# A change to a kernel

A Trainium2 kernel in raw Bass. Each change is traced through the code before it is run; then its result is given, and at the end why.

## The inputs

From the reference program:

~~~python
kernel_name = 'mk_gnn_preln_d1_gnn_r32_4bff94'
_drawn_inputs = setup_inputs
def setup_inputs(seed: int=0):
    np.random.seed(seed)
    _w = jnp.asarray
    def _rec_inputs():
        import jax
        import jax.numpy as jnp
        _gk = jax.random.key(seed)
        x = -1.686e-05 + 1 * jax.random.normal(jax.random.fold_in(_gk, 1), (3125, 160), jnp.float32)
        _s = jax.random.randint(jax.random.fold_in(_gk, 2), (25000,), 0, 3125, jnp.int32)
        _d = jax.random.randint(jax.random.fold_in(_gk, 3), (25000,), 0, 3125, jnp.int32)
        _loop = jnp.arange(3125, dtype=jnp.int32)
        src = jnp.concatenate([_s, _d, _loop])
        dst = jnp.concatenate([_d, _s, _loop])
        _o = jnp.argsort(dst, stable=True)
        src = src[_o]
        dst = dst[_o]
        edge_attr_4 = -0.000107899 + 1.00008 * jax.random.normal(jax.random.fold_in(_gk, 11), (53125, 4), jnp.float32)
        edge_attr_8 = jax.random.uniform(jax.random.fold_in(_gk, 12), (53125, 8), jnp.float32, 0.0, 1)
        return (x, src, dst, edge_attr_4, edge_attr_8)
    x, src, dst, edge_attr_4, edge_attr_8 = _rec_inputs()
    def _L0_gnn_setup():
        import jax, jax.numpy as jnp
        import numpy as np
        N = 50000
        E = 25000
        MUL0 = 64
        MUL1 = 32
        NB = 8
        HID = 64
        WNUM = MUL0 + MUL0 + MUL1 + MUL1
        D_IN = MUL0 + 3 * MUL1
        AVG_DEG = E / N
        key = jax.random.key(seed)
        ks = jax.random.split(key, 16)
        p = lambda i, s: jax.random.normal(ks[i], s, jnp.float32)
        return {'node_features': p(0, (N, D_IN)), 'edge_sh': p(1, (E, 4)), 'edge_embed': jax.random.uniform(ks[2], (E, NB), jnp.float32), 'W1_s': p(3, (MUL0, MUL0)), 'W1_v': p(4, (MUL1, MUL1)), 'fc_w1': p(5, (NB, HID)), 'fc_b1': jnp.zeros((HID,), jnp.float32), 'fc_w2': p(6, (HID, WNUM)) * 0.1, 'fc_b2': jnp.zeros((WNUM,), jnp.float32), 'W2_s': p(7, (96, 96)), 'W2_v': p(8, (96, MUL1)), 'Wsc_s': p(9, (MUL0, 96)), 'Wsc_v': p(10, (MUL1, MUL1)), 'edge_index': jax.random.randint(ks[11], (2, E), 0, N)}
    _L0_gnn_all = _L0_gnn_setup()
    _L0_gnn_in = {k: v for k, v in _L0_gnn_all.items() if k in ('W1_s', 'W1_v', 'fc_w1', 'fc_b1', 'fc_w2', 'fc_b2', 'W2_s', 'W2_v', 'Wsc_s', 'Wsc_v')}
    del _L0_gnn_all
    return {'x': x, 'src': src, 'dst': dst, 'edge_attr_4': edge_attr_4, 'edge_attr_8': edge_attr_8, 'L0_gnn_W1_s': _L0_gnn_in['W1_s'], 'L0_gnn_W1_v': _L0_gnn_in['W1_v'], 'L0_gnn_fc_w1': _L0_gnn_in['fc_w1'], 'L0_gnn_fc_b1': _L0_gnn_in['fc_b1'], 'L0_gnn_fc_w2': _L0_gnn_in['fc_w2'], 'L0_gnn_fc_b2': _L0_gnn_in['fc_b2'], 'L0_gnn_W2_s': _L0_gnn_in['W2_s'], 'L0_gnn_W2_v': _L0_gnn_in['W2_v'], 'L0_gnn_Wsc_s': _L0_gnn_in['Wsc_s'], 'L0_gnn_Wsc_v': _L0_gnn_in['Wsc_v']}
def setup_inputs(seed=0):
    import zlib
    import numpy as np
    out = dict(_drawn_inputs(seed))
    spreads = {'L0_gnn_fc_b1': (0.0, 0.1), 'L0_gnn_fc_b2': (0.0, 0.1)}
    factors = {}
    for name, (base, spread) in spreads.items():
        noise = np.random.default_rng([zlib.crc32(name.encode()), seed]).standard_normal(out[name].shape)
        drawn = base * np.exp(spread * noise) if base else spread * noise
        out[name] = jnp.asarray(drawn.astype(out[name].dtype))
    for name, factor in factors.items():
        out[name] = (out[name] * factor).astype(out[name].dtype)
    return out
~~~

## The kernel

This version passes the check below. Parts that the changes do not touch are left out, as marked.

~~~python
from contextlib import ExitStack
import concourse.bass as bass
from concourse import mybir
F32 = mybir.dt.float32
I32 = mybir.dt.int32
ALU = mybir.AluOpType
ACT = mybir.ActivationFunctionType
AX = mybir.AxisListType
N = 3125
E = 53125
D = 160
S0, V0, NC = 64, 32, 3
VD = V0 * NC
NB, HID, WN = 8, 64, 192
TE = 128
QT = 4
NQ = -(-E // (TE * QT))
NT = NQ * QT
EP = NT * TE
SLOTS = 4
NI = NQ // SLOTS
WIN = 16
AC = 4
NTN = 125
NN = N // NTN
WIDE = 112
G = 5
NG = NN // G
LEAD = 3
EPS = 1e-5
ZEROS, ZERO_DMA, ZERO_POOL = 2048, 6144, 9300
WARM_NODES = 17
PC = 320
assert NI * SLOTS == NQ and NN * NTN == N and NG * G == NN and NI - LEAD == NN - 2
def build(nc, x, src_t, dst_t, dst_q, sh_t, emb_t, w1s, w1v, fc1, fb1, fc2, fb2, w2s, w2v, wscs, wscv, out):
    ctx = ExitStack()
    with ctx:
        def sb(name, shape, dt=F32):
            return ctx.enter_context(nc.sbuf_tensor(name, shape, dt))
        def sem(name):
            return ctx.enter_context(nc.semaphore(name))
        x_flat = sb("x_sb", [NTN, NN * D])
        z_flat = sb("z_sb", [NTN, NN * D])
        hT_flat = sb("hT", [VD, NN * 2 * NTN])
        x_sb = x_flat.rearrange("p (t d) -> p t d", d=D)
        z_sb = z_flat.rearrange("p (t d) -> p t d", d=D)
        hT = hT_flat.rearrange("p (t a n) -> p t a n", a=2, n=NTN)
        wo_v = sb("wo_v", [VD, V0])
        wo_s = sb("wo_s", [128, 96])
        w_s = sb("w_s", [VD, S0 + 96])
        w_own = sb("w_own", [VD, NC, V0])
        fc1_sb = sb("fc1_sb", [32 + 2 * NB, 2 * HID])
        emb = sb("emb", [32 + 2 * NB, SLOTS, TE])
        fb1_sb = sb("fb1_sb", [2 * HID, 1])
        fc2_sb = sb("fc2_sb", [2 * HID, WN])
        fb2_sb = sb("fb2_sb", [128, WN])
        hid = sb("hid", [128, 2, 2, TE])
        src_sb = sb("src_sb", [128, NT], I32)
        dstrel = sb("dstrel", [128, NT + QT])
        sh_sb = sb("sh_sb", [128, NT + QT, 4])
        iota = sb("iota", [128, WIN])
        M = sb("M", [128, QT, WIN])
        S = sb("S", [128, 2, QT, WIN, 4])
        base = sb("base", [1, NT])
        base_i = sb("base_i", [1, NT], I32)
        widest_i = sb("widest_i", [1, 1], I32)
        agg = sb("agg", [128, (N + WIN) * AC])
        ps = ctx.enter_context(nc.psum_tensor("ps", [128, 8, 512], F32))
        table = nc.dram_tensor("table", [N, D], F32, kind="Internal").ap()
        dmin_d = nc.dram_tensor("dmin_d", [NQ, QT], F32, kind="Internal").ap()
        spread_d = nc.dram_tensor("spread_d", [NQ, QT], F32, kind="Internal").ap()
        agg_v = agg[:, 0:N * AC].rearrange("p (n c) -> p n c", c=AC)
        xv = x.rearrange("(t p) d -> p t d", p=NTN)
        tablev = table.rearrange("(t p) d -> p t d", p=NTN)
        def vec(ap):
            return ap.rearrange("p (m c) -> p c m", c=NC)
        tmp = ctx.enter_context(ExitStack())
        def sbt(name, shape, dt=F32):
            return tmp.enter_context(nc.sbuf_tensor(name, shape, dt))
# ... lines 80 to 104 left out
        s_pz, s_ident, s_iota, s_agg, s_zero, s_clear, s_cact = (
            sem("s_" + n) for n in ("pz", "ident", "iota", "agg", "zero", "clear", "cact"))
# ... lines 107 to 114 left out
            (w_v_in[:, 1, :], wscv.unsqueeze(1).broadcast_to([V0, NC, V0])),
        ]
        other_loads = [
            (fc1_sb[g:g + NB, 0:HID], fc1) for g in (0, 32)] + [(fc1_sb[g + NB:g + 2 * NB, HID:], fc1) for g in (0, 32)] + [
            (fb1_sb[0:HID, :], fb1), (fb1_sb[HID:, :], fb1), (fc2_sb[0:HID, :], fc2), (fc2_sb[HID:, :], fc2),
            (fb2_sb[:, :], fb2.broadcast_to([128, WN])),
            (wo_v[:, :], w2v), (wo_s[0:S0, :], w2s[0:S0, :]), (wo_s[96:128, :], w2s[S0:96, :]),
        ]
        stores = [(0, 6, 3), (6, 12, 6), (12, 18, 9), (18, 22, 11), (22, NN, 13)]
        TABLE_IN = 32 * len(stores)
        def hT_ps(t):
            return ps[0:VD, t % 4, 0:2 * NTN].rearrange("p (a n) -> p a n", a=2)
        def prod_ps(t):
            return ps[0:NTN, 4 + (t // 2) % 4, 256 * (t % 2):256 * (t % 2) + S0 + 128]
        def pair_ps(k):
            return ps[0:NTN, 4 + k % 4, :].rearrange("p (t d) -> p t d", d=256)[:, :, 0:D]
        with nc.Block() as block:
            @block.sync
            def _(sp):
                for g in range(NG):
                    for lo, hi in ((0, WIDE), (WIDE, NTN)):
                        sp.dma_start(x_sb[lo:hi, g * G:g * G + G, :], xv[lo:hi, g * G:g * G + G, :]).then_inc(s_x[g], 16)
                sp.dma_start(dq[:, :, :], dst_q).then_inc(s_dq, 16)
                sp.dma_start(src_sb[:, :], src_t).then_inc(s_idx, 16)
                sp.dma_start(dst_sb[:, :], dst_t).then_inc(s_idx, 16)
                sp.dma_start(sh_sb[:, :, :], sh_t).then_inc(s_idx, 16)
                sp.wait_ge(s_agg, 1)
                for lo in range(0, ZERO_DMA, ZEROS):
                    sp.dma_start(agg[:, lo:lo + ZEROS], zeros[:, :]).then_inc(s_clear, 16)
                sp.wait_ge(s_oz, 1)
                for dst, w in other_loads:
                    sp.dma_start(dst, w).then_inc(s_wo, 16)
                for t0, t1, pairs in stores:
                    sp.wait_ge(s_sb, pairs)
                    for lo, hi in ((0, WIDE), (WIDE, NTN)):
                        sp.dma_start(tablev[lo:hi, t0:t1, :], prod[lo:hi, t0:t1, :]).then_inc(s_tabw, 16)
            @block.gpsimd
            def _(pool):
                nc.gpsimd.memset(ident[:, :], 0.0).then_inc(s_ident, 1)
                pool.wait_ge(s_ident, 1)
                nc.gpsimd.affine_select(out=ident[:, :], in_=ident[:, :], compare_op=ALU.not_equal, fill=1.0, base=0,
                                        pattern=[[-1, 128]], channel_multiplier=1).then_inc(s_ident, 1)
                nc.gpsimd.iota(qrow[:, :], pattern=[[0, 1]], base=0, channel_multiplier=NTN,
                               allow_small_or_imprecise_dtypes=True).then_inc(s_iota, 1)
                nc.gpsimd.memset(fc1_sb[:, :], 0.0)
                nc.gpsimd.memset(wo_s[:, :], 0.0).then_inc(s_oz, 1)
                nc.gpsimd.memset(dstrel[:, NT:], 0.0)
                nc.gpsimd.iota(iota[:, :], pattern=[[1, WIN]], base=0, channel_multiplier=0,
                               allow_small_or_imprecise_dtypes=True).then_inc(s_iota, 1)
                nc.gpsimd.memset(zeros[:, :], 0.0).then_inc(s_agg, 1)
                pool.wait_ge(s_mm, 1)
                nc.gpsimd.dma_start(dmin_d, dmin[:, :]).then_inc(s_mmout, 16)
                nc.gpsimd.dma_start(spread_d, spread[:, :]).then_inc(s_mmout, 16)
                pool.wait_ge(s_mmout, 32)
                flat = dmin_d.rearrange("q t -> (q t)").unsqueeze(0)
                nc.gpsimd.dma_start(minb[:, :], flat.broadcast_to([128, NT])).then_inc(s_mmb, 16)
                nc.gpsimd.dma_start(base[:, :], flat).then_inc(s_mmb, 16)
                nc.gpsimd.dma_start(spreadrow[:, :], spread_d.rearrange("q t -> (q t)").unsqueeze(0)).then_inc(
                    s_mmb, 16)
                pool.wait_ge(s_spread, 1)
                nc.gpsimd.memset(agg[:, ZERO_DMA:ZERO_POOL], 0.0).then_inc(s_agg, 1)
                pool.wait_ge(s_iota, 2)
                pool.wait_ge(s_agg, 2)
# ... lines 178 to 191 left out
                def h_columns(t):
                    act.wait_ge(s_hT, t + 1)
                    nc.scalar.activation(hT[:, t, :, :], hT_ps(t), ACT.Relu).then_inc(s_hTsb, 1)
                def products(k):
                    t1 = min(2 * k + 2, NN)
                    act.wait_ge(s_prod, t1)
                    nc.scalar.copy(prod[:, 2 * k:t1, :], pair_ps(k)[:, 0:t1 - 2 * k, :]).then_inc(s_sb, 1)
                def clear(lo, hi):
                    nc.scalar.copy(agg[:, lo:hi], zero[:, 0:1].broadcast_to([128, hi - lo])).then_inc(s_cact, 1)
                def std(g):
                    act.wait_ge(s_stat, g + 1)
                    sl = slice(g * G, g * G + G)
                    nc.scalar.activation(rstd[:, sl], meanvar[:, sl, 1], ACT.Sqrt, bias=eps[:, 0:1]).then_inc(s_std, 1)
# ... lines 205 to 216 left out
            def _(dve):
                chain = [0]
                def link(ins):
                    chain[0] += 1
                    ins.then_inc(s_dve, 1)
                    dve.wait_ge(s_dve, chain[0])
                def tile_stats(g):
                    dve.wait_ge(s_x[g], 32)
                    for t in range(g * G, g * G + G):
                        nc.vector.bn_stats(stats[:, t, :], x_sb[:, t, :]).then_inc(s_tstat, 1)
                def mean_and_variance(g):
                    dve.wait_ge(s_tstat, g * G + G)
                    for t in range(g * G, g * G + G):
                        ins = nc.vector.bn_aggr(meanvar[:, t, :], stats[:, t, :])
                    ins.then_inc(s_stat, 1)
                def scale_and_bias(g):
                    sl = slice(g * G, g * G + G)
                    dve.wait_ge(s_std, g + 1)
                    link(nc.vector.reciprocal(rstd[:, sl], rstd[:, sl]))
                    nc.vector.scalar_tensor_tensor(nmr[:, sl], meanvar[:, sl, 0], -1.0, rstd[:, sl],
                                                   ALU.mult, ALU.mult).then_inc(s_rstd, 1)
                    dve.wait_ge(s_rstd, g + 1)
                def normalised(g):
                    for t in range(g * G, g * G + G):
                        nc.vector.tensor_scalar(z_sb[:, t, :], x_sb[:, t, :], rstd[:, t:t + 1], nmr[:, t:t + 1],
                                                ALU.mult, ALU.add).then_inc(s_z, 1)
                def minima():
                    dve.wait_ge(s_dq, 16)
                    dve.wait_ge(s_iota, 1)
                    nc.vector.tensor_reduce(dmax[:, :], dq[:, :, :], AX.X, ALU.max)
                    link(nc.vector.tensor_reduce(dmin[:, :], dq[:, :, :], AX.X, ALU.min))
                    link(nc.vector.scalar_tensor_tensor(early[:, :], dmin[:, :], -float(SLOTS),
                                                        qrow[:, :].broadcast_to([NQ, QT]), ALU.mult, ALU.add))
                    nc.vector.tensor_tensor(spread[:, :], dmax[:, :], dmin[:, :], ALU.subtract)
                    link(nc.vector.tensor_scalar(early[:, :], early[:, :], float(NTN * (SLOTS * (LEAD - 1) - 2)), float(WIN),
                                                 ALU.is_gt, ALU.mult))
                    nc.vector.tensor_tensor(spread[:, :], spread[:, :], early[:, :], ALU.add).then_inc(s_mm, 1)
                def output_weights():
                    dve.wait_ge(s_wo, 16 * len(other_loads))
                    dve.wait_ge(s_wn, 16 * len(node_loads))
                    nc.vector.tensor_tensor(w_own[:, :, :], w_v_in[:, 1, :].unsqueeze(1).broadcast_to([VD, NC, V0]),
                                            own_c[:, :].unsqueeze(2).broadcast_to([VD, NC, V0]), ALU.mult)
                    for ap, k in ((wo_v[:, :], c), (wo_s[0:96, :], c), (wo_s[96:128, :], c * 3.0 ** -0.5)):
                        nc.vector.tensor_scalar_mul(ap, ap, k)
                def windows():
                    dve.wait_ge(s_idx, 48)
                    dve.wait_ge(s_mmb, 48)
                    link(nc.vector.scalar_tensor_tensor(dstrel[:, 0:NT], dst_sb[:, :], float(WIN), minb[:, :],
                                                        ALU.add, ALU.subtract))
                    nc.vector.tensor_scalar_add(base[:, :], base[:, :], -float(WIN))
                    link(nc.vector.tensor_reduce(widest[:, :], spreadrow[:, :], AX.X, ALU.max))
                    nc.vector.tensor_scalar_add(widest_i[:, :], widest[:, :], 1.0).then_inc(s_spread, 1)
                    dve.wait_ge(s_spread, 1)
                nc.vector.memset(zero[:, :], 0.0).then_inc(s_zero, 1)
                nc.vector.memset(eps[:, :], EPS).then_inc(s_zero, 1)
                nc.vector.memset(ps[64:96, 0:4, 0:2 * NTN], 0.0).then_inc(s_pz, 1)
                nc.vector.memset(w_s[S0:VD, :], 0.0)
                b, c = V0 ** -0.5, (2.0 / 96.0) ** 0.5
                nc.vector.memset(w_tab[:, V0 * NC:], 0.0).then_inc(s_own, 1)
                dve.wait_ge(s_ident, 2)
                link(nc.vector.tensor_reduce(own_c[:, :], ident[0:VD, 0:VD].rearrange("p (m c) -> p c m", c=NC),
                                             AX.X, ALU.add))
# ... lines 279 to 297 left out
            def _(pe):
                pe.wait_ge(s_ident, 2)
                for _ in range(WARM_NODES):
                    nc.tensor.matmul(ps[:, 7, 0:128], ident[:, :], ident[:, :], start=True, stop=True)
                pe.wait_ge(s_pz, 1)
                for t in range(NN + 2):
                    if t < NN:
# ... lines 305 to 310 left out
                    if t >= 2:
# ... lines 312 to 317 left out
                        nc.tensor.matmul(prod_ps(u)[:, 0:128], hT[:, u, 0, :], w_s[:, 0:128], start=True, stop=True)
                        nc.tensor.matmul(prod_ps(u)[:, S0:S0 + 128], hT[:, u, 1, :], w_tab[:, :],
                                         start=True, stop=True).then_inc(s_prod, 1)
        tmp.close()
        gath = sb("gath", [128, SLOTS, QT, D])
        P = sb("P", [128, 2, QT, PC])
        aggT = sb("aggT", [128, AC, NTN])
        hTt = sb("hTt", [VD, 2, NTN])
        gates = [sb(f"gates{k}", [NTN, V0]) for k in range(3)]
        xh = [sb(f"xh{k}", [NTN, D]) for k in range(3)]
        res = [sb(f"res{k}", [NTN, D]) for k in range(3)]
        p_emb = [sem(f"p_emb{u}") for u in range(SLOTS)]
        p_gath = [sem(f"p_gath{u}") for u in range(SLOTS)]
        p_last = [sem(f"p_last{j}") for j in range(QT)]
        p_hidps, p_hid, p_w, p_prod, p_S, p_out, p_agg, p_win = (
            sem("p_" + n) for n in ("hidps", "hid", "w", "prod", "S", "out", "agg", "win"))
        p_prime, p_seed, p_M = (sem("p_" + n) for n in ("prime", "seed", "M"))
        n_cols, n_ps, n_act, n_xh, n_gate, n_res, n_out = (
            sem("n_" + n) for n in ("cols", "ps", "act", "xh", "gate", "res", "out"))
        pass_sems = p_emb + p_gath + p_last + [p_prime, p_seed, p_M, p_hidps, p_hid, p_w, p_prod, p_S, p_out, p_agg, p_win,
                                      n_cols, n_ps, n_act, n_xh, n_gate, n_res, n_out]
        def hid_ps(g):
            return ps[:, g, 0:TE]
        hid_both = ps[:, 0:2, 0:TE]
        def w_ps(u):
            return ps[:, 2 + 2 * (u % 2):4 + 2 * (u % 2), :].rearrange("p b (j w) -> p (b j) w", j=2)
        def out_ps(q):
            bank = 0 if isinstance(q, int) and q == NQ - 2 else 6
            return ps[:, bank, 0:QT * WIN * AC].rearrange("p (j n c) -> p j n c", j=QT, c=AC)
        def last_ps(j):
            lo = WIN * AC * (j % 2) * (j < 2)
            return ps[:, (2, 2, 3, 6)[j], lo:lo + WIN * AC].rearrange("p (n c) -> p n c", c=AC)
        o_ps = [ps[0:NTN, 7, 0:WN], ps[0:NTN, 7, 0:WN], ps[0:NTN, 1, 0:WN]]
        def of(t):
            return 0 if not isinstance(t, int) or t < NN - 2 else t - (NN - 3)
        end = nc.values_load(widest_i[0:1, 0:1], min_val=1, max_val=N + WIN,
                             skip_runtime_bounds_check_because="dst lies in [0, N)")
        def passes():
            with nc.Block() as block:
                @block.sync
                def _(sp):
                    def step(i, u):
                        q = i * SLOTS + u
                        if not (isinstance(i, int) and i == 0):
                            sp.wait_ge(p_hidps, q - SLOTS + 1)
                        sp.dma_start(emb[:, u, :], emb_t[:, bass.ds(q * TE, TE)]).then_inc(p_emb[u], 16)
                    def store(t):
                        sp.wait_ge(n_res, t + 1)
                        sp.dma_start(out[bass.ds(t * NTN, NTN), :], res[of(t)][:, :]).then_inc(n_out, 16)
# ... lines 367 to 397 left out
                def _(act):
                    def node_columns(t, added):
                        act.wait_ge(p_agg, added)
                        if not (isinstance(t, int) and t == 0):
                            act.wait_ge(n_ps, t)
                        nc.scalar.copy(aggT[:, :, :], agg[:, bass.ds(t * (NTN * AC), NTN * AC)].rearrange(
                            "p (n c) -> p c n", c=AC))
                        nc.scalar.copy(hTt.rearrange("p a n -> p (a n)"),
                                       hT_flat[:, bass.ds(t * (2 * NTN), 2 * NTN)]).then_inc(n_cols, 1)
                    def node_tile(t):
                        k = of(t)
                        act.wait_ge(n_ps, t + 1)
                        if not (isinstance(t, int) and (t == 0 or k)):
                            act.wait_ge(n_out, t * 16)
                        nc.scalar.activation(gates[k][:, :], o_ps[k][:, S0:96], ACT.Silu)
                        nc.scalar.activation(res[k][:, 0:S0], o_ps[k][:, 0:S0], ACT.Silu).then_inc(n_act, 1)
                    def step(i, u, tile=None):
                        q = i * SLOTS + u
                        act.wait_ge(p_hidps, q + 1)
                        if not (isinstance(i, int) and q < 2):
                            act.wait_ge(p_w, q - 1)
                        nc.scalar.activation(hid[:, u % 2, :, :], hid_both, ACT.Silu, bias=fb1_sb[:, 0:1]).then_inc(p_hid, 1)
                        if isinstance(i, int) and i == 0 and u < 2:
                            act.wait_ge(p_prime, 2 * u + 2)
                        else:
                            act.wait_ge(p_prod, q - 1)
                        nc.scalar.copy(w_ps(u)[:, :, 0:WN],
                                       fb2_sb[:, :].unsqueeze(1).broadcast_to([128, QT, WN])).then_inc(p_seed, 1)
                        if tile is not None and u == 0:
                            node_columns(tile, q * QT - 2 * QT)
                        if tile is not None and u == 1:
                            node_tile(tile)
# ... lines 430 to 441 left out
                def _(dve):
                    nc.vector.tensor_scalar_add(dstrel[:, 0:NT], dstrel[:, 0:NT], -float(WIN))
                    nc.vector.tensor_scalar(base[:, :], base[:, :], float(WIN), float(N - 1),
                                            ALU.add, ALU.min).then_inc(p_win, 1)
                    dve.wait_ge(p_win, 1)
                    nc.vector.tensor_scalar_mul(base_i[:, :], base[:, :], float(AC)).then_inc(p_win, 1)
                    dve.wait_ge(p_win, 2)
                    def matches(q):
                        t = q * QT
                        if not (isinstance(q, int) and q == 0):
                            dve.wait_ge(p_S, q)
                        nc.vector.tensor_tensor(M[:, :, :], iota[:, :].unsqueeze(1).broadcast_to([128, QT, WIN]),
                                                dstrel[:, bass.ds(t, QT)].unsqueeze(2).broadcast_to([128, QT, WIN]),
                                                ALU.is_equal).then_inc(p_M, 1)
                    def selectors(q, u):
                        dve.wait_ge(p_M, q + 1)
                        nc.vector.tensor_tensor(
                            S[:, u % 2, :, :, :], M[:, :, :].unsqueeze(3).broadcast_to([128, QT, WIN, 4]),
                            sh_sb[:, bass.ds(q * QT, QT), :].unsqueeze(2).broadcast_to([128, QT, WIN, 4]),
                            ALU.mult).then_inc(p_S, 1)
                    def products(i, q, u):
                        dve.wait_ge(p_gath[u], (i + 1) * (16 * QT))
                        dve.wait_ge(p_w, q + 1)
                        w, g, pu = w_ps(u), gath[:, u, :, :], P[:, u % 2, :, :]
                        nc.vector.tensor_tensor(pu[:, :, 0:128].rearrange("p j (a m) -> p j a m", a=2),
                                                w[:, :, 0:128].rearrange("p j (a m) -> p j a m", a=2),
                                                g[:, :, 0:S0].unsqueeze(2).broadcast_to([128, QT, 2, S0]), ALU.mult)
                        for a in range(2):
                            lo = 128 + V0 * a
                            ins = nc.vector.tensor_tensor(
                                pu[:, :, 128:PC].rearrange("p j (c a m) -> p j c a m", c=NC, a=2)[:, :, :, a, :],
                                w[:, :, lo:lo + V0].unsqueeze(2).broadcast_to([128, QT, NC, V0]),
                                g[:, :, S0:D].rearrange("p j (c m) -> p j c m", c=NC), ALU.mult)
                        ins.then_inc(p_prod, 1)
                    def last_products(j):
                        u = SLOTS - 1
                        dve.wait_ge(p_last[j], 16)
                        dve.wait_ge(p_w, NQ)
                        w, g, pj = w_ps(u)[:, j, :], gath[:, u, j, :], P[:, u % 2, j, :]
                        nc.vector.tensor_tensor(
                            pj[:, 0:128].rearrange("p (a m) -> p a m", a=2),
                            w[:, 0:128].rearrange("p (a m) -> p a m", a=2),
                            g[:, 0:S0].unsqueeze(1).broadcast_to([128, 2, S0]), ALU.mult)
                        nc.vector.tensor_tensor(
                            pj[:, 128:PC].rearrange("p (c a m) -> p c a m", c=NC, a=2),
                            w[:, 128:WN].rearrange("p (a m) -> p a m", a=2).unsqueeze(1).broadcast_to([128, NC, 2, V0]),
                            g[:, S0:D].rearrange("p (c m) -> p c m", c=NC).unsqueeze(2).broadcast_to([128, NC, 2, V0]),
                            ALU.mult).then_inc(p_prod, 1)
                    def columns(q):
                        return nc.values_load_multi_w_load_instructions(
                            base_i[0:1, bass.ds(q * QT, QT)], engines=[mybir.EngineType.DVE], min_val=0,
                            max_val=(N - 1) * AC, skip_runtime_bounds_check_because="base is clamped to [0, N)")[1]
                    def add_windows(q, u, cols, more=True):
                        dve.wait_ge(p_out, q + 1)
                        for j in range(QT):
                            if more and j == 0:
                                matches(q + 2)
                            if more and j == 1:
                                selectors(q + 2, u)
                            if not (isinstance(q, int) and q == 0 and j == 0):
                                dve.wait_ge(p_agg, q * QT + j)
                            a = agg[:, bass.ds(cols[j], WIN * AC)]
                            nc.vector.tensor_tensor(a, out_ps(q)[:, j, :, :].rearrange("p n c -> p (n c)"), a,
                                                    ALU.add).then_inc(p_agg, 1)
                    def last_add(j, col):
                        dve.wait_ge(p_out, NQ + max(j, 1))
                        dve.wait_ge(p_agg, NT - QT + j)
                        a = agg[:, bass.ds(col, WIN * AC)]
                        nc.vector.tensor_tensor(a, last_ps(j).rearrange("p n c -> p (n c)"), a, ALU.add).then_inc(p_agg, 1)
                    def with_input(t):
                        if not (isinstance(t, int) and (t == 0 or of(t))):
                            dve.wait_ge(n_res, t)
                        nc.vector.scalar_tensor_tensor(xh[of(t)][:, :], z_flat[:, bass.ds(t * D, D)], 0.0,
                                                       x_flat[:, bass.ds(t * D, D)], ALU.max, ALU.add).then_inc(n_xh, 1)
                    def gated(t):
                        dve.wait_ge(n_act, t + 1)
                        g = gates[of(t)][:, :].unsqueeze(1).broadcast_to([NTN, NC, V0])
                        v = o_ps[of(t)][:, 96:192].rearrange("p (c m) -> p c m", c=NC)
                        nc.vector.tensor_tensor(vec(res[of(t)][:, S0:D]), v, g, ALU.mult).then_inc(n_gate, 1)
                    def residual(t):
                        dve.wait_ge(n_xh, t + 1)
                        dve.wait_ge(n_gate, t + 1)
                        r = res[of(t)][:, :]
                        nc.vector.tensor_tensor(r, r, xh[of(t)][:, :], ALU.add).then_inc(n_res, 1)
                    def step(i, u, tile=None):
                        q = i * SLOTS + u
                        if isinstance(i, int) and q < 2:
                            matches(q)
                            selectors(q, u)
                        else:
                            cols = columns(q - 2)
                            if tile is not None and u == 0:
                                dve.wait_ge(n_cols, tile + 1)
                            add_windows(q - 2, u, cols)
                        if isinstance(i, int) and q == NQ - 1:
                            return last(tile)
                        products(i, q, u)
                        if tile is not None:
                            if u == 1:
                                with_input(tile)
                            if u == 2:
                                gated(tile)
                            if u == 3:
                                residual(tile)
                    def last(tile):
                        residual(tile)
                        last_products(0)
                        with_input(NN - 2)
                        last_products(1)
                        with_input(NN - 1)
                        cols, rest = columns(NQ - 2), columns(NQ - 1)
                        dve.wait_ge(n_cols, NN - 1)
                        add_windows(NQ - 2, SLOTS - 2, cols, more=False)
                        last_products(2)
                        last_products(3)
                        for j in range(QT):
                            last_add(j, rest[j])
                        gated(NN - 2)
                        residual(NN - 2)
                        gated(NN - 1)
                        residual(NN - 1)
# ... lines 563 to 568 left out
                    for u in range(SLOTS):
                        step(NI - 1, u, NI - 1 - LEAD)
                    dve.wait_ge(p_agg, NT)
                @block.tensor
                def _(pe):
                    def prime(bank):
                        nc.tensor.matmul(ps[:, bank, 0:256 + WN], x_flat[:, 0:128], x_flat[:, 0:256 + WN],
                                         start=True, stop=True).then_inc(p_prime, 1)
                    def hidden(i, q, u):
                        pe.wait_ge(p_emb[u], (i + 1) * 16)
                        if not (isinstance(q, int) and q < 1):
                            pe.wait_ge(p_hid, q)
                        for g in range(2):
                            r = slice(32 * g, 32 * g + 2 * NB)
                            ins = nc.tensor.matmul(hid_ps(g), fc1_sb[r, :], emb[r, u, :], start=True, stop=True)
                        ins.then_inc(p_hidps, 1)
                    def weights(q, u):
                        pe.wait_ge(p_hid, q + 1)
                        pe.wait_ge(p_seed, q + 1)
                        for g in range(2):
                            for h in range(2):
                                r = slice(HID * h, HID * h + HID)
                                ins = nc.tensor.matmul(w_ps(u)[:, 2 * h + g, 0:WN], hid[r, u % 2, g, :], fc2_sb[r, :],
                                                       start=False, stop=True, skip_group_check=True)
                        ins.then_inc(p_w, 1)
                    def scatter_tile(pj, sj, oj):
                        nc.tensor.matmul(oj[0:64, :, 0:3], pj[:, 64:128], sj[:, :, 1:4], start=True, stop=True)
                        nc.tensor.matmul(oj[0:64, :, 3], pj[:, 0:64], sj[:, :, 0], start=True, stop=True)
                        for c in range(NC):
                            lo = 128 + 64 * c
                            ins = nc.tensor.matmul(oj[64:128, :, c:4:3 - c], pj[:, lo:lo + 64], sj[:, :, 0:2 + c:1 + c],
                                                   start=(c == 0), stop=(c == NC - 1), skip_group_check=True)
                        return ins
                    def scatter(q, u):
                        pe.wait_ge(p_prod, q + 1)
                        pe.wait_ge(p_S, q + 1)
                        if isinstance(q, int) and q == NQ - 2:
                            pe.wait_ge(p_hid, NQ)
                        elif not (isinstance(q, int) and q < 1):
                            pe.wait_ge(p_agg, q * QT)
                        for j in range(QT):
                            ins = scatter_tile(P[:, u % 2, j, :], S[:, u % 2, j, :, :], out_ps(q)[:, j, :, :])
                        ins.then_inc(p_out, 1)
                    def last_scatter(j):
                        u = SLOTS - 1
                        pe.wait_ge(p_prod, NQ + j)
                        if j == 0:
                            pe.wait_ge(p_S, NQ)
                        if j == 3:
                            pe.wait_ge(p_agg, NT - 2 * QT)
                        scatter_tile(P[:, u % 2, j, :], S[:, u % 2, j, :, :], last_ps(j)).then_inc(p_out, 1)
                    def own_part(o, h0, h1):
                        nc.tensor.matmul(o[:, 0:96], h0, w_s[:, S0:], start=True, stop=False, skip_group_check=True)
                        nc.tensor.matmul(o[:, 96:192], h1, w_own.rearrange("p c k -> p (c k)"),
                                         start=False, stop=False, skip_group_check=True)
                    def sums_part(o, sums):
                        nc.tensor.matmul(o[:, 0:96], sums[3], wo_s[:, :], start=False, stop=False, skip_group_check=True)
                        for k in range(NC):
                            ins = nc.tensor.matmul(o[:, 96 + V0 * k:96 + V0 * (k + 1)], sums[k][0:VD, :], wo_v[:, :],
                                                   start=False, stop=(k == NC - 1), skip_group_check=True)
                        ins.then_inc(n_ps, 1)
                    def node_tile(t):
                        pe.wait_ge(n_cols, t + 1)
                        if not (isinstance(t, int) and t == 0):
                            pe.wait_ge(n_gate, t)
                        own_part(o_ps[0], hTt[:, 0, :], hTt[:, 1, :])
                        sums_part(o_ps[0], [aggT[:, k, :] for k in range(AC)])
                    def step(i, u, tile=None):
                        q = i * SLOTS + u
                        first = isinstance(i, int) and i == 0
                        hidden(i, q, u)
                        if not (first and u < 1):
                            weights(q - 1, u - 1)
                        if not (first and u < 2):
                            scatter(q - 2, u)
                        if tile is not None and u == 1:
                            node_tile(tile)
# ... lines 646 to 661 left out
                    last_scatter(3)
                    pe.wait_ge(p_agg, NT)
                    sums_part(o_ps[2], [agg_v[:, N - NTN:N, k] for k in range(AC)])
            nums = [s.num for s in pass_sems]
# ... lines 666 to 671 left out
def kernel(**inputs):
    import numpy as np
    import concourse.bacc as bacc
    from concourse.bass_utils import run_bass_kernel_spmd as run
    a = {k: np.asarray(v) for k, v in inputs.items()}
    pad = EP - E
    src = np.pad(a["src"], (0, pad), mode="edge")
    dst = np.pad(a["dst"], (0, pad), mode="edge")
    sh = np.pad(a["edge_attr_4"], ((0, pad + QT * TE), (0, 0)))
    emb = np.pad(a["edge_attr_8"], ((0, pad), (0, 0))).reshape(NQ, 2, 2, TE, NB).transpose(2, 1, 4, 0, 3)
    emb = np.pad(emb.reshape(2, 2 * NB, NQ * TE), ((0, 0), (0, 32 - 2 * NB), (0, 0))).reshape(64, NQ * TE)[:32 + 2 * NB]
    p = "L0_gnn_"
    arrays = {
        "x": a["x"],
        "src_t": src.reshape(NT, TE).T,
# ... lines 687 to 698 left out
    aps = [nc.dram_tensor(k, v.shape, mybir.dt.from_np(v.dtype), kind="ExternalInput").ap() for k, v in arrays.items()]
    o = nc.dram_tensor("out", (N, D), F32, kind="ExternalOutput").ap()
# ... lines 701 to 704 left out
~~~

## The check

Each version is built for the chip and then run in the instruction-level simulator with its race detector on. The run must end, and the outputs must be finite and agree with the reference within bounds. A version can fail by a data race, a semaphore race, a deadlock, NaN or inf, wrong values, a read of memory that it has not written, or a refusal by the build. The simulator fills memory that was never written with NaN and refuses most reads of bytes that still belong to an earlier tile.

## Change 1, to the kernel above

~~~diff
--- before.py
+++ after.py
@@ -30,7 +30,7 @@
 EPS = 1e-5
 ZEROS, ZERO_DMA, ZERO_POOL = 2048, 6144, 9300
 WARM_NODES = 17
-PC = 320
+PC = 256
 assert NI * SLOTS == NQ and NN * NTN == N and NG * G == NN and NI - LEAD == NN - 2
 def build(nc, x, src_t, dst_t, dst_q, sh_t, emb_t, w1s, w1v, fc1, fb1, fc2, fb2, w2s, w2v, wscs, wscv, out):
     ctx = ExitStack()
@@ -45,7 +45,7 @@
         x_sb = x_flat.rearrange("p (t d) -> p t d", d=D)
         z_sb = z_flat.rearrange("p (t d) -> p t d", d=D)
         hT = hT_flat.rearrange("p (t a n) -> p t a n", a=2, n=NTN)
-        wo_v = sb("wo_v", [VD, V0])
+        wo_v = sb("wo_v", [128, 2, 2, V0])
         wo_s = sb("wo_s", [128, 96])
         w_s = sb("w_s", [VD, S0 + 96])
         w_own = sb("w_own", [VD, NC, V0])
@@ -59,8 +59,7 @@
         dstrel = sb("dstrel", [128, NT + QT])
         sh_sb = sb("sh_sb", [128, NT + QT, 4])
         iota = sb("iota", [128, WIN])
-        M = sb("M", [128, QT, WIN])
-        S = sb("S", [128, 2, QT, WIN, 4])
+        S = sb("S", [128, 2, QT, WIN, 5])
         base = sb("base", [1, NT])
         base_i = sb("base_i", [1, NT], I32)
         widest_i = sb("widest_i", [1, 1], I32)
@@ -118,7 +117,9 @@
             (fc1_sb[g:g + NB, 0:HID], fc1) for g in (0, 32)] + [(fc1_sb[g + NB:g + 2 * NB, HID:], fc1) for g in (0, 32)] + [
             (fb1_sb[0:HID, :], fb1), (fb1_sb[HID:, :], fb1), (fc2_sb[0:HID, :], fc2), (fc2_sb[HID:, :], fc2),
             (fb2_sb[:, :], fb2.broadcast_to([128, WN])),
-            (wo_v[:, :], w2v), (wo_s[0:S0, :], w2s[0:S0, :]), (wo_s[96:128, :], w2s[S0:96, :]),
+            (wo_v[0:VD, 0, 0, :], w2v), (wo_v[96:128, 0, 1, :], w2v[S0:VD, :]),
+            (wo_v[0:S0, 1, 0, :], w2v[0:S0, :]), (wo_v[S0:VD, 1, 1, :], w2v[S0:VD, :]),
+            (wo_s[0:S0, :], w2s[0:S0, :]), (wo_s[96:128, :], w2s[S0:96, :]),
         ]
         stores = [(0, 6, 3), (6, 12, 6), (12, 18, 9), (18, 22, 11), (22, NN, 13)]
         TABLE_IN = 32 * len(stores)
@@ -157,6 +158,7 @@
                 nc.gpsimd.iota(qrow[:, :], pattern=[[0, 1]], base=0, channel_multiplier=NTN,
                                allow_small_or_imprecise_dtypes=True).then_inc(s_iota, 1)
                 nc.gpsimd.memset(fc1_sb[:, :], 0.0)
+                nc.gpsimd.memset(wo_v[:, :, :, :], 0.0)
                 nc.gpsimd.memset(wo_s[:, :], 0.0).then_inc(s_oz, 1)
                 nc.gpsimd.memset(dstrel[:, NT:], 0.0)
                 nc.gpsimd.iota(iota[:, :], pattern=[[1, WIN]], base=0, channel_multiplier=0,
@@ -256,7 +258,7 @@
                     dve.wait_ge(s_wn, 16 * len(node_loads))
                     nc.vector.tensor_tensor(w_own[:, :, :], w_v_in[:, 1, :].unsqueeze(1).broadcast_to([VD, NC, V0]),
                                             own_c[:, :].unsqueeze(2).broadcast_to([VD, NC, V0]), ALU.mult)
-                    for ap, k in ((wo_v[:, :], c), (wo_s[0:96, :], c), (wo_s[96:128, :], c * 3.0 ** -0.5)):
+                    for ap, k in ((wo_v[:, :, :, :], c), (wo_s[0:96, :], c), (wo_s[96:128, :], c * 3.0 ** -0.5)):
                         nc.vector.tensor_scalar_mul(ap, ap, k)
                 def windows():
                     dve.wait_ge(s_idx, 48)
@@ -321,6 +323,8 @@
         tmp.close()
         gath = sb("gath", [128, SLOTS, QT, D])
         P = sb("P", [128, 2, QT, PC])
+        xsh = sb("xsh", [128, QT, NC, V0])
+        dot = sb("dot", [128, QT, V0])
         aggT = sb("aggT", [128, AC, NTN])
         hTt = sb("hTt", [VD, 2, NTN])
         gates = [sb(f"gates{k}", [NTN, V0]) for k in range(3)]
@@ -331,10 +335,10 @@
         p_last = [sem(f"p_last{j}") for j in range(QT)]
         p_hidps, p_hid, p_w, p_prod, p_S, p_out, p_agg, p_win = (
             sem("p_" + n) for n in ("hidps", "hid", "w", "prod", "S", "out", "agg", "win"))
-        p_prime, p_seed, p_M = (sem("p_" + n) for n in ("prime", "seed", "M"))
+        p_prime, p_seed, p_M, p_xsh, p_dot = (sem("p_" + n) for n in ("prime", "seed", "M", "xsh", "dot"))
         n_cols, n_ps, n_act, n_xh, n_gate, n_res, n_out = (
             sem("n_" + n) for n in ("cols", "ps", "act", "xh", "gate", "res", "out"))
-        pass_sems = p_emb + p_gath + p_last + [p_prime, p_seed, p_M, p_hidps, p_hid, p_w, p_prod, p_S, p_out, p_agg, p_win,
+        pass_sems = p_emb + p_gath + p_last + [p_prime, p_seed, p_M, p_xsh, p_dot, p_hidps, p_hid, p_w, p_prod, p_S, p_out, p_agg, p_win,
                                       n_cols, n_ps, n_act, n_xh, n_gate, n_res, n_out]
         def hid_ps(g):
             return ps[:, g, 0:TE]
@@ -445,37 +449,49 @@
                                             ALU.add, ALU.min).then_inc(p_win, 1)
                     dve.wait_ge(p_win, 1)
                     nc.vector.tensor_scalar_mul(base_i[:, :], base[:, :], float(AC)).then_inc(p_win, 1)
-                    dve.wait_ge(p_win, 2)
-                    def matches(q):
-                        t = q * QT
-                        if not (isinstance(q, int) and q == 0):
-                            dve.wait_ge(p_S, q)
-                        nc.vector.tensor_tensor(M[:, :, :], iota[:, :].unsqueeze(1).broadcast_to([128, QT, WIN]),
-                                                dstrel[:, bass.ds(t, QT)].unsqueeze(2).broadcast_to([128, QT, WIN]),
+                    nc.vector.memset(ps[64:128, 0, TE:QT * WIN * AC], 0.0).then_inc(p_win, 1)
+                    nc.vector.memset(ps[64:128, 6, 0:QT * WIN * AC], 0.0).then_inc(p_win, 1)
+                    dve.wait_ge(p_win, 4)
+                    def matches(q, u):
+                        nc.vector.tensor_tensor(S[:, u % 2, :, :, 4],
+                                                iota[:, :].unsqueeze(1).broadcast_to([128, QT, WIN]),
+                                                dstrel[:, bass.ds(q * QT, QT)].unsqueeze(2).broadcast_to([128, QT, WIN]),
                                                 ALU.is_equal).then_inc(p_M, 1)
                     def selectors(q, u):
                         dve.wait_ge(p_M, q + 1)
                         nc.vector.tensor_tensor(
-                            S[:, u % 2, :, :, :], M[:, :, :].unsqueeze(3).broadcast_to([128, QT, WIN, 4]),
+                            S[:, u % 2, :, :, 0:4], S[:, u % 2, :, :, 4].unsqueeze(3).broadcast_to([128, QT, WIN, 4]),
                             sh_sb[:, bass.ds(q * QT, QT), :].unsqueeze(2).broadcast_to([128, QT, WIN, 4]),
                             ALU.mult).then_inc(p_S, 1)
+                    def dots(i, q, u, j0=0, j1=QT):
+                        if not (isinstance(i, int) and q == NQ - 1):
+                            dve.wait_ge(p_gath[u], (i + 1) * (16 * QT))
+                        nc.vector.tensor_tensor(
+                            xsh[:, j0:j1, :, :], gath[:, u, j0:j1, S0:D].rearrange("p j (c m) -> p j c m", c=NC),
+                            sh_sb[:, bass.ds(q * QT + j0, j1 - j0), 0:NC].unsqueeze(3).broadcast_to([128, j1 - j0, NC, V0]),
+                            ALU.mult).then_inc(p_xsh, 1)
+                        dve.wait_ge(p_xsh, q + 1 + j0)
+                        if not (isinstance(q, int) and q == 0 and j0 == 0):
+                            dve.wait_ge(p_prod, q + j0)
+                        nc.vector.tensor_reduce(dot[:, j0:j1, :], xsh[:, j0:j1, :, :].rearrange("p j c m -> p j m c"),
+                                                AX.X, ALU.add).then_inc(p_dot, 1)
                     def products(i, q, u):
-                        dve.wait_ge(p_gath[u], (i + 1) * (16 * QT))
                         dve.wait_ge(p_w, q + 1)
                         w, g, pu = w_ps(u), gath[:, u, :, :], P[:, u % 2, :, :]
                         nc.vector.tensor_tensor(pu[:, :, 0:128].rearrange("p j (a m) -> p j a m", a=2),
                                                 w[:, :, 0:128].rearrange("p j (a m) -> p j a m", a=2),
                                                 g[:, :, 0:S0].unsqueeze(2).broadcast_to([128, QT, 2, S0]), ALU.mult)
-                        for a in range(2):
-                            lo = 128 + V0 * a
-                            ins = nc.vector.tensor_tensor(
-                                pu[:, :, 128:PC].rearrange("p j (c a m) -> p j c a m", c=NC, a=2)[:, :, :, a, :],
-                                w[:, :, lo:lo + V0].unsqueeze(2).broadcast_to([128, QT, NC, V0]),
-                                g[:, :, S0:D].rearrange("p j (c m) -> p j c m", c=NC), ALU.mult)
-                        ins.then_inc(p_prod, 1)
+                        nc.vector.tensor_tensor(
+                            pu[:, :, 128:128 + VD].rearrange("p j (c m) -> p j c m", c=NC),
+                            w[:, :, 128:160].unsqueeze(2).broadcast_to([128, QT, NC, V0]),
+                            g[:, :, S0:D].rearrange("p j (c m) -> p j c m", c=NC), ALU.mult)
+                        dve.wait_ge(p_dot, q + 1)
+                        nc.vector.tensor_tensor(pu[:, :, 128 + VD:PC], w[:, :, 160:WN], dot[:, :, :],
+                                                ALU.mult).then_inc(p_prod, 1)
                     def last_products(j):
                         u = SLOTS - 1
                         dve.wait_ge(p_last[j], 16)
+                        dots(NI - 1, NQ - 1, u, j, j + 1)
                         dve.wait_ge(p_w, NQ)
                         w, g, pj = w_ps(u)[:, j, :], gath[:, u, j, :], P[:, u % 2, j, :]
                         nc.vector.tensor_tensor(
@@ -483,10 +499,12 @@
                             w[:, 0:128].rearrange("p (a m) -> p a m", a=2),
                             g[:, 0:S0].unsqueeze(1).broadcast_to([128, 2, S0]), ALU.mult)
                         nc.vector.tensor_tensor(
-                            pj[:, 128:PC].rearrange("p (c a m) -> p c a m", c=NC, a=2),
-                            w[:, 128:WN].rearrange("p (a m) -> p a m", a=2).unsqueeze(1).broadcast_to([128, NC, 2, V0]),
-                            g[:, S0:D].rearrange("p (c m) -> p c m", c=NC).unsqueeze(2).broadcast_to([128, NC, 2, V0]),
-                            ALU.mult).then_inc(p_prod, 1)
+                            pj[:, 128:128 + VD].rearrange("p (c m) -> p c m", c=NC),
+                            w[:, 128:160].unsqueeze(1).broadcast_to([128, NC, V0]),
+                            g[:, S0:D].rearrange("p (c m) -> p c m", c=NC), ALU.mult)
+                        dve.wait_ge(p_dot, NQ + j)
+                        nc.vector.tensor_tensor(pj[:, 128 + VD:PC], w[:, 160:WN], dot[:, j, :],
+                                                ALU.mult).then_inc(p_prod, 1)
                     def columns(q):
                         return nc.values_load_multi_w_load_instructions(
                             base_i[0:1, bass.ds(q * QT, QT)], engines=[mybir.EngineType.DVE], min_val=0,
@@ -495,7 +513,7 @@
                         dve.wait_ge(p_out, q + 1)
                         for j in range(QT):
                             if more and j == 0:
-                                matches(q + 2)
+                                matches(q + 2, u)
                             if more and j == 1:
                                 selectors(q + 2, u)
                             if not (isinstance(q, int) and q == 0 and j == 0):
@@ -526,7 +544,7 @@
                     def step(i, u, tile=None):
                         q = i * SLOTS + u
                         if isinstance(i, int) and q < 2:
-                            matches(q)
+                            matches(q, u)
                             selectors(q, u)
                         else:
                             cols = columns(q - 2)
@@ -535,6 +553,7 @@
                             add_windows(q - 2, u, cols)
                         if isinstance(i, int) and q == NQ - 1:
                             return last(tile)
+                        dots(i, q, u)
                         products(i, q, u)
                         if tile is not None:
                             if u == 1:
@@ -592,12 +611,10 @@
                                                        start=False, stop=True, skip_group_check=True)
                         ins.then_inc(p_w, 1)
                     def scatter_tile(pj, sj, oj):
-                        nc.tensor.matmul(oj[0:64, :, 0:3], pj[:, 64:128], sj[:, :, 1:4], start=True, stop=True)
-                        nc.tensor.matmul(oj[0:64, :, 3], pj[:, 0:64], sj[:, :, 0], start=True, stop=True)
-                        for c in range(NC):
-                            lo = 128 + 64 * c
-                            ins = nc.tensor.matmul(oj[64:128, :, c:4:3 - c], pj[:, lo:lo + 64], sj[:, :, 0:2 + c:1 + c],
-                                                   start=(c == 0), stop=(c == NC - 1), skip_group_check=True)
+                        nc.tensor.matmul(oj[0:64, :, 0:3], pj[:, 64:128], sj[:, :, 0:3], start=True, stop=True)
+                        nc.tensor.matmul(oj[64:128, :, 0], pj[:, 128:192], sj[:, :, 3], start=True, stop=True)
+                        nc.tensor.matmul(oj[0:64, :, 3], pj[:, 0:64], sj[:, :, 3], start=True, stop=True)
+                        ins = nc.tensor.matmul(oj[64:128, :, 1:4:2], pj[:, 192:PC], sj[:, :, 3:5], start=True, stop=True)
                         return ins
                     def scatter(q, u):
                         pe.wait_ge(p_prod, q + 1)
@@ -623,9 +640,13 @@
                                          start=False, stop=False, skip_group_check=True)
                     def sums_part(o, sums):
                         nc.tensor.matmul(o[:, 0:96], sums[3], wo_s[:, :], start=False, stop=False, skip_group_check=True)
-                        for k in range(NC):
-                            ins = nc.tensor.matmul(o[:, 96 + V0 * k:96 + V0 * (k + 1)], sums[k][0:VD, :], wo_v[:, :],
-                                                   start=False, stop=(k == NC - 1), skip_group_check=True)
+                        nc.tensor.matmul(o[:, 96:160], sums[0], wo_v[:, 0, :, :].rearrange("p a k -> p (a k)"),
+                                         start=False, stop=False, skip_group_check=True)
+                        nc.tensor.matmul(o[:, 128:192], sums[1][0:VD, :],
+                                         wo_v[0:VD, 1, :, :].rearrange("p a k -> p (a k)"),
+                                         start=False, stop=False, skip_group_check=True)
+                        ins = nc.tensor.matmul(o[:, 160:192], sums[2][0:S0, :], wo_v[0:S0, 0, 0, :],
+                                               start=False, stop=True, skip_group_check=True)
                         ins.then_inc(n_ps, 1)
                     def node_tile(t):
                         pe.wait_ge(n_cols, t + 1)
@@ -677,7 +698,7 @@
     pad = EP - E
     src = np.pad(a["src"], (0, pad), mode="edge")
     dst = np.pad(a["dst"], (0, pad), mode="edge")
-    sh = np.pad(a["edge_attr_4"], ((0, pad + QT * TE), (0, 0)))
+    sh = np.pad(a["edge_attr_4"][:, [1, 2, 3, 0]], ((0, pad + QT * TE), (0, 0)))
     emb = np.pad(a["edge_attr_8"], ((0, pad), (0, 0))).reshape(NQ, 2, 2, TE, NB).transpose(2, 1, 4, 0, 3)
     emb = np.pad(emb.reshape(2, 2 * NB, NQ * TE), ((0, 0), (0, 32 - 2 * NB), (0, 0))).reshape(64, NQ * TE)[:32 + 2 * NB]
     p = "L0_gnn_"
~~~

### Trace

1. Hunks in order.
   - `PC` 320 to 256.
   - `wo_v` becomes [128,2,2,32]. `M` goes. `S` gets a fifth component.
   - Four `wo_v` loads, one Pool memset of `wo_v`, and a scaling over all of it.
   - New SBUF `xsh`, `dot`. New semaphores `p_xsh`, `p_dot`, both in `pass_sems`.
   - DVE prologue: memsets of `ps[64:128, 0, 128:256]` and `ps[64:128, 6, 0:256]`. The `p_win` wait rises to 4.
   - `matches` writes `S[..., 4]`. `selectors` reads it.
   - `dots` is new. `products` and `last_products` write P 128:224 and 224:256.
   - `scatter_tile` has four matmuls. `sums_part` has four.
   - Host `sh` order becomes [1,2,3,0].

2. Does the algebra survive? sj columns are now sh1, sh2, sh3, sh0, match.
   - oj[0:64, 0:3] = P[64:128] by sh1..3, and oj[0:64, 3] = P[0:64] by sh0, as before.
   - oj[64:128, 0] = P[128:192] by sh0: rows 64:96 hold v0, rows 96:128 hold v1.
   - oj[64:128, 1:4:2] = P[192:256] by (sh0, match). Column 1 rows 64:96 hold v2·sh0. Column 3 rows 96:128 hold w·dot, where dot is the sum of v_c·sh_{c+1}.
   - By-products: column 3 rows 64:96 and column 1 rows 96:128.
   The shapes agree: [16,3], [16], [16], [16,2].

3. Does `sums_part` read those rows properly?
   - `sums[0]`, 128 rows, onto 96:160: rows 0:96 by w2v give vector component 0. Rows 96:128 by w2v[64:96] give the v1 part at 128:160.
   - `sums[1][0:96]` onto 128:192: rows 0:64 give component 1, and rows 64:96 give the v2 part at 160:192.
   - `sums[2][0:64]` onto 160:192 gives component 2.
   - `wo_s` rows 64:96 are zero, so the finite by-product in column 3 vanishes. Column 1 rows 96:128 are not read.
   The unloaded corners of `wo_v` are zeroed before the `wo_s` memset that raises `s_oz`, on which the SP loads wait. Each Pool core takes its own 16 partitions in order, so a completed `wo_s` memset covers the earlier one. The load count follows `len(other_loads)`. Values hold.

4. Is column 2 of rows 64:128 ever unwritten when DVE adds it?
   - Bank 6: the new memset covers it.
   - Bank 0, used by q = NQ-2: columns 128:256 come from the memset, columns 0:128 from `hid_ps(0)`, whose 128 stationary columns fill all partitions.
   - `last_ps` 0..2 lie in banks 2 and 3, columns 0:128, inside the seeded 0:192.
   - `last_ps(3)` is in bank 6.
   All are finite, and `sums[2][0:S0]` drops those rows. `start=True` clears bits, not data, by the Trainium skill's PSUM page, so zeros persist. No NaN from here.

5. Are `S` reuses ordered now that the `p_S` wait in `matches` is gone? S[0] at q = 2 was read by scatter(0). `add_windows(0)` first waits `p_out` ≥ 1, which follows that scatter. A middle trip q = 100 waits `p_out` ≥ 99, past scatter(98), which itself waited `p_S` ≥ 99. `selectors` waits `p_M` ≥ q+1 before reading component 4. For q = 0 and 1 the two slots are fresh. Closed.

6. Counts in `dots`. NQ = 104, NI = 26.
   - q = 0: `p_xsh` to 1, wait 1; no `p_prod` wait; `p_dot` to 1; products waits 1.
   - q = 1: waits `p_prod` 1, so the old `dot` has been read. The next `xsh` write follows the earlier `p_dot` wait.
   - q = 50: waits 51, 50, 51, all reached by DVE's own earlier instructions.
   - Last, j = 0..3 with q = 103: `p_xsh` 104+j; `p_prod` 103+j, where 103 products plus j have run; `p_dot` 104+j.
   The gather wait is skipped there and `p_last[j]` is taken instead. No deadlock and no stale read.

7. P reuse: `products(q)` overwrites the slot of q-2 after `add_windows(q-2)` waited for its scatter. The last write to slot 1 follows scatter(101) the same way. Operand legality: each `tensor_tensor` has at most one PSUM input, and the new P products pair `w` in PSUM with SBUF data. Matmul K is 128, 96 and 64 from partition 0. Legal.

8. Space: in the first phase wo_v +384, S +512, M -256. Later P -2048, xsh +1536, dot +512, again +640 net. The growth is small.

9. `p_win`: the increments are all DVE's. Wait 1 can only be met by the first, because the others are issued after it. Wait 4 takes all four. No semaphore race.

10. Who else touches banks 6 and 0 around the two memsets? Bank 6: the first scatter waits `p_prod` ≥ 1, and products come after DVE's wait on `p_win` 4. Ordered.
    Bank 0: PE's `hidden(0, 0, 0)` writes `ps[:, 0, 0:128]` on all partitions after `pe.wait_ge(p_emb[u], 16)`. The `p_hid` wait is skipped at q < 1. `p_emb[0]` is raised by an SP DMA, which at i = 0 waits for nothing. ACT then reads `hid_both` after `p_hidps` ≥ 1. None of these follows `p_win`. Columns 128:256 are disjoint from 0:128, so no byte is shared. Yet the Trainium skill's PSUM page says two engines in one bank × quadrant at once collide even at disjoint columns. Quadrants 2 and 3 of bank 0 are shared by memset and matmul.

11. Could timing hide it? DVE runs three short instructions before this memset, and the embedding DMA carries about 2 µs of fixed cost, so actual overlap is unlikely though not excluded. Part of PE's list is left out, and the printed chain contains no edge. Elsewhere the kernel orders by bank: `last_add(0)` waits `NQ + max(j, 1)` so that the second scatter into bank 2 is finished. The new memset has no such wait on the PE side.

12. Weighing: algebra, counts, initialisation and reuse all close. The one open place is the bank 0 memset against the early `hidden` matmuls, from `hidden(0)` on, and ACT's first reads of them, unordered by any printed semaphore. If ordering is judged per bank, this is a PSUM bank conflict in the first steps of the pass. If only shared bytes or real overlap count, the version passes. The forecast leans to the conflict, with real doubt.

Verdict before the run: it fails with a data race (chance of passing: 47 in 100).

### Result

The version failed with a data race.

~~~text
PsumBankConflict: PSUM bank conflict (core 0): PE WRITE(ps) and the earlier DVE WRITE(ps) both use PSUM bank 0, partitions 64-95, and nothing orders them: the earlier instruction is DVE instruction #110 and engine PE is only synchronized with DVE instructions through #106.
Prior Instruction I-2253 : DVE Memset out=[dt.float32@ps_set+262272:[[4096, 64], [1, 128]]] mode=Const constant=0  update:S[p_win]++1
Current Instruction I-3574 :  PE Matmult wait:S[p_emb0]>=16 out=[dt.float32@ps_set:[[4096, 128], [1, 128]]] in=[dt.float32@emb_set:[[512, 16], [1, 128]], dt.float32@fc1_sb_set:[[128, 16], [1, 128]]] start_tensor_calc=True stop_tensor_calc=True tile_size=(32, 128) tile_position=(0, 0) 
~~~

## Trying a fix

Step 10 found it: DVE instruction #110, the memset of `ps[64:128, 0, TE:QT * WIN * AC]`, and the first matmul of `hidden`, waiting only for `p_emb0` ≥ 16, share bank 0, partitions 64-95. PE is synchronized with DVE only through #106, so it needs `p_win` ≥ 4 first.

~~~diff
--- before.py
+++ after.py
@@ -598,4 +598,6 @@
                         if not (isinstance(q, int) and q < 1):
                             pe.wait_ge(p_hid, q)
+                        else:
+                            pe.wait_ge(p_win, 4)
                         for g in range(2):
                             r = slice(32 * g, 32 * g + 2 * NB)
~~~

All four `p_win` increments come from DVE before it waits for anything from PE, so the new wait ends and counts every one of them. It orders both memsets before the first `hidden`; the first read by ACT follows through `p_hidps`, and later matmuls follow in PE order. No space is added. The remaining risk is a later fault that the first one hid, in the new sums or in the left-out lines; none shows in the printed code. Chance of passing: 87 in 100.

The patched version passed the check.

The run confirms that the `p_win` wait closes the reported conflict and that the conflict hid no second fault that the check finds; the patched version was not run on a chip. It cures the fault and keeps the whole change, giving up the overlap of the first `hidden` with DVE's prologue. "so it needs `p_win` ≥ 4" says too much: bank 0's memset makes the third increment, and the fourth is bank 6's, already ordered through `p_prod`.

## Why change 1 failed

The deciding rule is order by bank and quadrant, whether or not the accesses share a byte. It comes from the Trainium skill's PSUM page, and the check applies it. Before the change, DVE first touched bank 0 in this pass at q = NQ-2, behind `p_out`, so the early `hidden` matmuls needed no wait on DVE.

On trn2 a true overlap raises `PSUM_COLLISION`, a colliding VectorE write is mostly dropped, and a colliding read, such as ACT's read of `hid_both`, mostly returns wrong data, so a run on a chip could end in an error or with wrong values. Whether the timing ever overlaps was not run; DMA latency makes it unlikely.

The trace in hindsight. The forecast was right, though its chance of passing, 47 in 100, was close to even. Step 10 decided it. Step 11's count of three short DVE instructions before the memset holds, but an unlikely overlap is not an order. The failing run settles step 12's doubt: ordering is judged per bank without shared bytes. The patched version bears out the closures of steps 2 to 7 as far as the check reaches.

To carry over. When a memset or other engine write into PSUM is added to prepare unused columns, list the accesses of every other engine to that bank and quadrant, before it and after it, and find the chain of waits or the barrier that orders each against it.
